# A change to a kernel

A Trainium2 kernel in raw Bass. Each change is traced through the code before it is run; then its result is given, and at the end why.

## The inputs

From the reference program:

~~~python
kernel_name = 'mk_adaln_d2_jaxref_r8_25bd88'
~~~

The reference program's inputs, by name, type and shape:

~~~text
L0_attn_x: float32 [8, 256, 128]
L0_attn_Wq: float32 [128, 128]
L0_attn_bq: float32 [128]
L0_attn_Wk: float32 [128, 128]
L0_attn_bk: float32 [128]
L0_attn_Wv: float32 [128, 128]
L0_attn_bv: float32 [128]
L0_attn_Wa: float32 [16, 128]
L0_attn_ba: float32 [16]
L0_attn_Wb: float32 [16, 128]
L0_attn_bb: float32 [16]
L0_attn_conv_q: float32 [128, 1, 4]
L0_attn_conv_k: float32 [128, 1, 4]
L0_attn_conv_v: float32 [128, 1, 4]
L0_attn_Wo: float32 [128, 128]
L0_attn_bo: float32 [128]
L0_ffn_rw1: float32 [128, 128]
L0_ffn_rb1: float32 [128]
L0_ffn_rw2: float32 [128, 8]
L0_ffn_rb2: float32 [8]
L0_ffn_we1: float32 [8, 128, 512]
L0_ffn_be1: float32 [8, 512]
L0_ffn_we2: float32 [8, 512, 128]
L0_ffn_be2: float32 [8, 128]
L0_c: float32 [8, 128]
L0_wmod: float32 [128, 768]
L1_attn_in_proj_w: float32 [144, 128]
L1_attn_conv_w: float32 [128, 1, 4]
L1_attn_conv_b: float32 [128]
L1_attn_w_base: float32 [16]
L1_attn_out_proj_w: float32 [128, 128]
L1_ffn_W_exp: float32 [128, 512]
L1_ffn_b_exp: float32 [512]
L1_ffn_up_weights: float32 [9, 256, 2, 2]
L1_ffn_up_bias: float32 [512]
L1_ffn_down_weights: float32 [9, 256, 2, 2]
L1_ffn_W_con: float32 [512, 128]
L1_ffn_b_con: float32 [128]
L1_ffn_down_bias: float32 [128]
L1_c: float32 [8, 128]
L1_wmod: float32 [128, 768]
~~~

## The kernel

This version passes the check below. Parts that the changes do not touch are left out, as marked.

~~~python
from contextlib import ExitStack
import numpy as np
import concourse.bass as bass
from concourse import mybir
from concourse.alu_op_type import AluOpType as ALU
P = 128
NB, SEQ = 8, 256
HEADS, DH = 16, 8
TWS = [32, 32, 64, 64, 64]
W = len(TWS)
T0 = [sum(TWS[:w]) for w in range(W + 1)]
TWM = max(TWS)
COLS = NB * TWM
CH = 4
HALF = 32
CPH = HALF // CH
C9 = CH + 1
H9 = NB * CPH * C9
HC = NB * HALF
BCM = COLS // CH
TAPS = 4
HALO = TAPS - 1
EXPERTS, HID = 8, 512
HT = HID // P
TTM = COLS // P
BW = 64
NV = SEQ // BW
EU = [(w, 0, NB) for w in range(W - 1)] + [(W - 1, 0, NB // 2), (W - 1, NB // 2, NB)]
# ... lines 29 to 37 left out
_w = [("bq", 1), ("bk", 1), ("bv", 1), ("ba", 1), ("bb", 1), ("bo", 1), ("rb1", 1),
      ("cq", TAPS), ("ck", TAPS), ("cv", TAPS), ("cx", TAPS), ("cb", 1), ("wbase", 1),
      ("be1", EXPERTS * HT), ("upb", HT), ("bcon", 1), ("downb", 1)]
# ... lines 41 to 46 left out
CONSTS = ["center", "mean", "headones", "ident"]
# ... lines 48 to 60 left out
def tiles(w):
    return ncols(w) // P
def batches(u):
    return EU[u][1:]
def etiles(u):
    w, a, b = EU[u]
    return range(a * TWS[w] // P, b * TWS[w] // P)
def mixed(u, e=0):
    return EXPERTS * sum(len(etiles(i)) for i in range(u)) + (e * len(etiles(u)) if e else 0)
def passes(w):
    return sum(EU[u][0] < w for u in range(len(EU)))
def expert_passes_for(s):
    v, _, b = SU[s]
    w = last_window(v)
    return passes(w) + sum(EU[u][0] == w and EU[u][1] < b for u in range(len(EU)))
# ... lines 76 to 100 left out
def program(nc, xT, mats, consts, cols, cT, wmod, wo_rep, rw2, rb2, be2, we1, we2, lower, w_exp,
            w_con, fold_mats, outT):
    ctx = ExitStack()
    with ctx:
        def sb(name, *shape):
            return ctx.enter_context(nc.sbuf_tensor(name, list(shape), fp32))
        def sem(name):
            return ctx.enter_context(nc.semaphore(name))
        x = sb("x", P, NB, SEQ)
        M = sb("M", P, len(MATS), P)
        C = sb("C", P, len(CONSTS), P)
# ... lines 112 to 119 left out
        rw2s = sb("rw2s", P, EXPERTS)
        rb2s = sb("rb2s", P, EXPERTS)
        be2s = sb("be2s", EXPERTS, P)
        we1s = sb("we1s", P, EXPERTS, HID)
        we2s = sb("we2s", P, EXPERTS, HT, P)
        low = sb("low", P, EXPERTS, EXPERTS)
        sq = sb("sq", P, COLS)
        rs = sq
        hf = sb("hf", P, NB, TWM + 1)
        h2 = [sb(f"h2{i}", P, COLS) for i in range(2)]
        hS0 = sb("hS", P, COLS)
        p = sb("p", P, 3, TWM // HALF * NB, HALF + HALO)
        ag = [sb(f"ag{i}", P, COLS) for i in range(2)]
        bg = sb("bg", P, COLS)
        G = [sb(f"G{j}", P, BCM, CH - j) for j in range(CH)]
        krep = [sb(f"krep{i}", P, DH, HC) for i in range(2)]
        wrep = [sb(f"wrep{i}", P, DH + 1, H9) for i in range(2)]
        wm = wrep[1][:, 0:6, :].rearrange("p a n -> p (a n)")[:, 0:12 * P].rearrange("p (l n) -> p l n", l=2)
        NA = 8
        A9 = [sb(f"A9{i}", P, DH, NB, C9) for i in range(NA)]
        NH_ = 8
        H = [sb(f"H{i}", P, DH + 1, NB, C9) for i in range(NH_)]
# ... lines 142 to 148 stand in the diff
        XX = sb("XX", P, 2, BCM, C9)
        QS = sb("QS", P, DH, HC)
        zb = sb("zb", P, 4, COLS)
        c3 = y = zb[:, 0:3, :]
        KK = zb
        norm2 = sb("norm2", P, 2, COLS)
        sq2 = nrm = tx = norm2
        kb = bg
        ssdb = sb("ssdb", P, 4, COLS)
        EE0 = sb("EE", P, NB, BW)
        last4 = krep[0][:, :, :].rearrange("p e n -> p (e n)").rearrange("p (a n) -> p a n", a=4)
        last2 = krep[1][:, :, :].rearrange("p e n -> p (e n)").rearrange("p (a n) -> p a n", a=4)
        hS1 = last2[:, 0, :]
        EE1 = last2[:, 1, :].rearrange("p (b t) -> p b t", b=NB)
        lg = sb("lg", P, TTM, EXPERTS)
        rank = sb("rank", P, TTM, EXPERTS)
        lmax = sb("lmax", P, TTM)
        ls = sb("ls", P, TTM, EXPERTS)
        ex = ls
        exm = sb("exm", P, TTM, EXPERTS)
        den = sb("den", P, TTM)
        rden = sb("rden", P, TTM)
        gate = [sb(f"gate{i}", P, TTM, EXPERTS) for i in range(2)]
        hidb = sb("hid", P, 2 * HT, COLS)
        hid = [hidb[:, i * HT:(i + 1) * HT, :] for i in range(2)]
        acc = [sb(f"acc{i}", P, TTM, P) for i in range(2)]
        gt = sb("gt", P, TTM, EXPERTS, EXPERTS)
        eq = sb("eq", P, TTM, EXPERTS, EXPERTS)
# ... lines 177 to 270 left out
        s_bo_done = sem("bo_done")
        s_r1_mm = sem("r1_mm")
        s_r1_done = sem("r1_done")
        s_lg_mm = sem("lg_mm")
        s_lg_done = sem("lg_done")
        s_lmax_done = sem("lmax_done")
        s_ls_done = sem("ls_done")
        s_ex_done = sem("ex_done")
        s_cmp_done = sem("cmp_done")
        s_route_q = sem("route_q")
        s_rank_done = sem("rank_done")
        s_exm_done = sem("exm_done")
        s_den_done = sem("den_done")
        s_rden_done = sem("rden_done")
# ... lines 285 to 292 stand in the diff
        s_acc_done = sem("acc_done")
        s_yT_mm = sem("yT_mm")
        s_yg_done = sem("yg_done")
        s_skip_done = sem("skip_done")
        s_gdb_done = sem("gdb_done")
        s_shift_done = sem("shift_done")
        s_x2_done = sem("x2_done")
        s_in_mm = sem("in_mm")
        s_dec_mm = sem("dec_mm")
        s_halo_done = sem("halo_done")
        s_xi_done = sem("xi_done")
        s_a_raw = sem("a_raw")
        s_ac_done = sem("ac_done")
        s_xc_tap = sem("xc_tap")
# ... lines 307 to 337 left out
        def pb(name, *shape):
            return ctx.enter_context(nc.psum_tensor(name, list(shape), fp32))
# ... lines 340 to 342 left out
        psB = pb("psB", P, COLS)
        psF = [pb(f"psF{i}", P, COLS) for i in range(2)]
        psS = [pb(f"psS{i}", P, COLS) for i in range(2)]
# ... lines 346 to 350 left out
        def cst(name):
            return C[:, CONSTS.index(name), :]
# ... lines 353 to 402 left out
        def var_bank(key):
            return "F0" if key in (("ssd", LASTS[1]), ("ffn", LASTS[1])) else "B"
        def ssd_banks(u):
            return ("S0", "S1") if u == LASTS[1] else ("X0", "X1")
        def up_bank(u, k):
            return f"F{k % 2}" if u == LASTS[1] else f"X{k % 2}"
        def conv_bank(u):
            return "F1" if u == LASTS[1] else "B"
        def back_bank(u):
            return "S0" if u + 1 == len(EU) else "X0"
        def Gw(n, j):
            return G[j][:, 0:ncols(n) // CH, :]
        bank = {"B": psB, "F0": psF[0], "F1": psF[1], "S0": psS[0], "S1": psS[1], "X0": X0, "X1": X1}
# ... lines 416 to 421 left out
        def _(sp):
            def loads():
                off = 0
                for n in range(W):
# ... lines 426 to 432 left out
                    if n == 0:
                        sp.dma_start(C[:, 1:, :], consts[:, 1:, :]).then_inc(s_const_in, 16)
# ... lines 435 to 444 left out
                sp.dma_start(be2s[:, :], be2).then_inc(s_exp_in, 16)
# ... lines 446 to 458 left out
            def spread_solved(h):
# ... lines 460 to 466 left out
                at, end = i * HC // CH, (i + 1) * HC // CH
                for e in range(DH):
                    sp.dma_start(wrep[h % 2][:, e, :], XX[e::DH, 1, at:end, :].rearrange("p g i -> p (g i)").unsqueeze(1).broadcast_to(
                        [HEADS, DH, H9])).then_inc(s_wrep_in[h % 2], 16)
                sp.dma_start(wrep[h % 2][:, DH, :], XX[:, 0, at:end, :].rearrange(
# ... lines 472 to 513 left out
        def _(pe):
            mm = nc.tensor.matmul
            read = {}
            def free(name):
                if name in read:
                    pe.wait_ge(*read[name])
            def center(key):
# ... lines 521 to 534 left out
                free(name)
                mm(bank[name][:, 0:k], cst("center"), src, start=True, stop=True).then_inc(s_ln_c, 1)
                read[name] = s_ln_n1, n + 1
            def variance(key):
# ... lines 539 to 544 left out
                free(name)
                mm(bank[name][:, 0:k], cst("mean"), sq[:, 0:k], start=True, stop=True).then_inc(s_ln_v, 1)
                read[name] = s_ln_log, n + 1
            def first_modulation():
                pe.wait_ge(s_csil_done, 1)
                pe.wait_ge(s_mod_in, 16)
                for i in range(2):
                    last = mm(X0[:, i * NB:(i + 1) * NB], wm[:, 0, i * P:(i + 1) * P], csil[:, 0, :], start=True, stop=True)
                last.then_inc(s_mod_mm, 1)
                read["X0"] = s_mod_scale, 2
            def modulation():
                pe.wait_ge(s_fold_in, 64)
                free("X1")
                for j in range(2, 12):
                    l, i = j // 6, j % 6
                    last = mm(X1[:, j * NB:(j + 1) * NB], wm[:, l, i * P:(i + 1) * P], csil[:, l, :], start=True, stop=True)
                last.then_inc(s_mod_mm, 1)
                read["X1"] = s_mod_read, 1
            def project(n, i):
# ... lines 564 to 568 left out
                free(name)
                if n == 0 and i == 3:
                    pe.wait_ge(s_rest_in, 16)
                if i < 3:
                    a, b = tokens_of_ln(n)
                    mm(bank[name][:, 0:NB * (b - a)], m(("wq", "wk", "wv")[i]), hf[:, :, a - T0[n]:b - T0[n]], start=True,
                       stop=True).then_inc(s_proj_mm, 1)
                    read[name] = s_p_done, 3 * n + i + 1
                else:
                    if n > 0:
                        pe.wait_ge(s_hf_carry, n)
                    mm(bank[name][:, 0:ncols(n)], m(("wa", "wb")[i - 3]), by_half(hf[:, :, 0:TWS[n]]), start=True,
                       stop=True).then_inc(s_proj_mm, 1)
                    read[name] = s_gate_raw, 2 * n + i - 2
            def square_sums(n, i):
                name = pair_banks(n)[i]
                pe.wait_ge(s_l2_sq, n + 1)
                free(name)
                mm(bank[name][:, 0:ncols(n)], cst("mean"), sq2[:, i, 0:ncols(n)], start=True, stop=True).then_inc(s_l2_mm, 1)
                read[name] = s_l2_root, 2 * n + i + 1
            def key_products(n, g):
# ... lines 590 to 593 left out
                free(name)
                k = sum((CH - 1 - j) * ncols(n) // CH for j in js)
                mm(bank[name][:, 0:k], cst("headones"), KK[:, g, 0:k], start=True, stop=True).then_inc(s_kk_mm, 1)
                read[name] = s_mj_done, made
# ... lines 598 to 606 left out
            def fold_up(i):
                maps = fold_operands(2 * i)
                free("X0")
                free("X1")
                for k in range(HT):
                    partners = [k] if len(maps) == 1 else [k, k ^ (1 << (i - 7))]
                    for a, (L, o) in enumerate(zip(maps, partners)):
                        first, final = a == 0, a == len(maps) - 1
                        if i < STAGES - 1:
                            last = mm(psM[:, k // 2, (k % 2) * (P + 1):(k % 2 + 1) * (P + 1)], L[:, k, :], wxT[:, o, :],
                                      start=first, stop=final)
                        else:
                            last = mm(psM[:, 0, k * P:(k + 1) * P], wxT[:, o, 0:P], L[:, k, :], start=first, stop=final)
                if i == STAGES - 1:
                    for k in range(HT):
                        for a, (L, o) in enumerate(zip(maps, [k, k ^ 2])):
                            last = mm(psM[:, 1, k:k + 1], L[:, k, :], wxT[:, o, P:P + 1], start=(a == 0), stop=(a == 1))
                last.then_inc(s_fold_mm, 1)
                read["X0"] = read["X1"] = s_fold_out, 2 * i + 1
            def fold_down(i):
                s = STAGES - 1 - i
                maps = fold_operands(2 * i + 1)
                free("F0")
                for k in range(HT):
                    partners = [k] if len(maps) == 1 else [k, k ^ (1 << (s - 7))]
                    for a, (L, o) in enumerate(zip(maps, partners)):
                        last = mm(psF[0][:, k * P:(k + 1) * P], L[:, k, :], wc[:, o, :], start=(a == 0),
                                  stop=(a == len(maps) - 1))
                last.then_inc(s_fold_mm, 1)
                read["F0"] = s_fold_out, 2 * i + 2
            def attn_out(h):
                w = [w for w in range(W) if h in halves(w)][0]
                at = (h - T0[w] // HALF) * HC
# ... lines 640 to 642 left out
                free("B")
                for e in range(DH):
                    last = mm(psB[:, at:at + HC], worep[:, e, :], QS[:, e, :], start=(e == 0), stop=(e == DH - 1))
                last.then_inc(s_attn_mm, 1)
                read["B"] = (s_x1_done, h + 1) if h in DIRECT else (s_ao_done, h + 1 - sum(i < h for i in DIRECT))
            def router(w):
                pe.wait_ge(s_ln_h, LN["moe", w] + 1)
                free("B")
                mm(psB[:, 0:ncols(w)], m("rw1"), h2[w % 2][:, 0:ncols(w)], start=True, stop=True).then_inc(s_r1_mm, 1)
                read["B"] = s_r1_done, w + 1
            def logits(w):
                pe.wait_ge(s_r1_done, w + 1)
                free("B")
                for t in range(tiles(w)):
                    last = mm(psB[:, t * EXPERTS:(t + 1) * EXPERTS], r1[:, t * P:(t + 1) * P], rw2s[:, :], start=True, stop=True)
                last.then_inc(s_lg_mm, 1)
                read["B"] = s_lg_done, w + 1
            def gate_rows(w):
                pe.wait_ge(s_gate_done, w + 1)
                free("B")
                for t in range(tiles(w)):
# ... lines 664 to 676 stand in the diff
                name = f"F{n % 2}"
                if e == 0 and k == 0:
                    if u == 0:
                        pe.wait_ge(s_we1_in, 16)
                    pe.wait_ge(s_ln_h, LN["moe", w] + 1)
                free(name)
                mm(bank[name][:, 0:(b - a) * TWS[w]], we1s[:, e, k * P:(k + 1) * P], h2[w % 2][:, a * TWS[w]:b * TWS[w]], start=True,
                   stop=True).then_inc(s_hid_mm, 1)
                read[name] = s_hid_done, n + 1
            def second(u, e, t):
                n = EXPERTS * u + e
                name = f"S{n % 2}"
                if t == 0:
                    if n == 0:
                        pe.wait_ge(s_we2_in, 16)
                    pe.wait_ge(s_hid_done, HT * (n + 1))
                    free(name)
                    read[name] = s_acc_done, mixed(u, e + 1)
                for k in range(HT):
                    last = mm(bank[name][:, t * P:(t + 1) * P], hid[n % 2][:, k, t * P:(t + 1) * P],
                              we2s[:, e, k, :], start=(k == 0), stop=(k == HT - 1))
# ... lines 698 to 708 stand in the diff
                name = ssd_banks(u)[0]
                pe.wait_ge(s_ln_h, LN["ssd", u] + 1)
                free(name)
                mm(bank[name][:, 0:scols(u)], m("win"), hs(u), start=True, stop=True).then_inc(s_in_mm, 1)
                read[name] = s_xi_done, u + 1
            def ssd_steps(u):
                name = ssd_banks(u)[1]
                pe.wait_ge(s_ln_h, LN["ssd", u] + 1)
                free(name)
                mm(bank[name][:, 0:scols(u)], m("wdec"), hs(u), start=True, stop=True).then_inc(s_dec_mm, 1)
                read[name] = s_a_raw, u + 1
            def ssd_conv(u):
                name = conv_bank(u)
                _, a, b = SU[u]
# ... lines 723 to 725 left out
                free(name)
                for j in range(TAPS):
                    last = mm(bank[name][:, 0:scols(u)], taps[:, j, :], xi[:, a:b, j:j + BW], start=(j == 0), stop=(j == TAPS - 1))
                last.then_inc(s_conv_mm, 1)
                read[name] = s_gx_done, u + 1
            def ssd_out(u):
                name = ssd_banks(u)[0]
                pe.wait_ge(s_yn_done, u + 1)
                free(name)
                mm(bank[name][:, 0:scols(u)], m("wout"), wide(u, 3), start=True, stop=True).then_inc(s_out_mm, 1)
                read[name] = s_x3_done, u + 1
            def ffn_up(u, k):
                name = up_bank(u, k)
                pe.wait_ge(s_ln_h, LN["ffn", u] + 1)
                free(name)
                mm(bank[name][:, 0:scols(u)], wx[:, k * P:(k + 1) * P], hs(u), start=True, stop=True).then_inc(s_u_mm, 1)
                read[name] = s_u_done, HT * u + k + 1
            def ffn_down(u):
                name = ssd_banks(u)[0]
                free(name)
                for k in range(HT):
                    pe.wait_ge(s_u_done, HT * u + k + 1)
                    last = mm(bank[name][:, 0:scols(u)], wc[:, k, :], wide(u, k), start=(k == 0), stop=(k == HT - 1))
# ... lines 749 to 756 stand in the diff
            center(("front", 1))
            for i in range(0, 5):
                project(0, i)
            variance(("front", 1))
            modulation()
            square_sums(0, 0)
            square_sums(0, 1)
            fold_up(0)
            project(1, 0)
            project(1, 1)
            fold_down(0)
            project(1, 2)
            key_products(0, 0)
            key_products(0, 1)
# ... lines 771 to 800 left out
            fold_down(8)
            center(("front", 3))
            first(0, 0, 0)
            first(0, 0, 1)
            router(0)
            first(0, 0, 2)
            first(0, 0, 3)
            logits(0)
            first(0, 1, 0)
            first(0, 1, 1)
            second(0, 0, 0)
            first(0, 1, 2)
            second(0, 0, 1)
            gate_rows(0)
# ... lines 815 to 821 stand in the diff
            variance(("front", 3))
            square_sums(2, 0)
            square_sums(2, 1)
            second(0, 1, 1)
            first(0, 3, 0)
            second(0, 2, 0)
            second(0, 2, 1)
            project(3, 0)
            for i in range(1, 4):
                first(0, 3, i)
            key_products(2, 0)
            key_products(2, 1)
            first(0, 4, 0)
            first(0, 4, 1)
# ... lines 836 to 862 left out
            project(3, 4)
            second(0, 6, 1)
            first(0, 7, 2)
            first(0, 7, 3)
            first(1, 0, 0)
            first(1, 0, 1)
            second(0, 7, 0)
            first(1, 0, 2)
            first(1, 0, 3)
            second(0, 7, 1)
            first(1, 1, 0)
            first(1, 1, 1)
            second(1, 0, 0)
            second(1, 0, 1)
# ... lines 877 to 888 stand in the diff
            first(1, 3, 0)
            attn_out(2)
            first(1, 3, 1)
            first(1, 3, 2)
            variance(("front", 4))
            square_sums(3, 0)
            square_sums(3, 1)
            second(1, 2, 0)
            second(1, 2, 1)
            first(1, 3, 3)
            first(1, 4, 0)
            first(1, 4, 1)
            second(1, 3, 0)
            first(1, 4, 2)
# ... lines 903 to 932 left out
            project(4, 4)
            first(2, 0, 0)
            logits(2)
            for i in range(1, 4):
                first(2, 0, i)
            second(1, 7, 0)
            second(1, 7, 1)
            first(2, 1, 0)
            second(2, 0, 0)
            second(2, 0, 1)
            first(2, 1, 1)
            first(2, 1, 2)
            second(2, 0, 2)
# ... lines 946 to 957 stand in the diff
            first(2, 3, 0)
            second(2, 1, 2)
            variance(("ssd", 0))
            square_sums(4, 0)
            first(2, 3, 1)
            second(2, 1, 3)
            second(2, 2, 0)
            square_sums(4, 1)
            first(2, 3, 2)
            second(2, 2, 1)
            second(2, 2, 2)
            attn_out(4)
            first(2, 3, 3)
# ... lines 971 to 1021 left out
            second(2, 7, 3)
            first(3, 1, 0)
            first(3, 1, 1)
            for i in range(0, 3):
                second(3, 0, i)
            first(3, 1, 2)
            ffn_up(0, 0)
            ffn_up(0, 1)
            first(3, 1, 3)
            first(3, 2, 0)
            second(3, 0, 3)
            ffn_up(0, 2)
            ffn_up(0, 3)
            second(3, 1, 0)
# ... lines 1036 to 1045 stand in the diff
            second(3, 1, 3)
            first(3, 3, 1)
            center(("ssd", 1))
            first(3, 3, 2)
            second(3, 2, 0)
            variance(("ssd", 1))
            for i in range(1, 4):
                second(3, 2, i)
            attn_out(6)
            first(3, 3, 3)
            ssd_steps(1)
            first(3, 4, 0)
            ssd_in(1)
            second(3, 3, 0)
# ... lines 1060 to 1088 left out
            center(("ffn", 1))
            router(4)
            first(3, 7, 2)
            variance(("ffn", 1))
            first(3, 7, 3)
            second(3, 6, 1)
            second(3, 6, 2)
            logits(4)
            second(3, 6, 3)
            second(3, 7, 0)
            second(3, 7, 1)
            first(4, 0, 0)
            second(3, 7, 2)
            for i in range(0, 4):
# ... lines 1103 to 1118 stand in the diff
            second(4, 0, 1)
            first(4, 2, 0)
            second(4, 1, 0)
            first(4, 2, 1)
            first(4, 2, 2)
            second(4, 1, 1)
            first(4, 2, 3)
            ssd_steps(2)
            ssd_in(2)
            first(4, 3, 0)
            first(4, 3, 1)
            second(4, 2, 0)
            second(4, 2, 1)
            first(4, 3, 2)
# ... lines 1133 to 1242 left out
        def _(act):
# ... lines 1244 to 1251 left out
            def load_center():
                nc.scalar.dma_start(C[:, 0, :], consts[:, 0, :]).then_inc(s_center_in, 16)
# ... lines 1254 to 1261 left out
            def ln_square(key):
# ... lines 1263 to 1267 left out
                nc.scalar.activation(sq[:, 0:k], bank[ln_bank(key)][:, 0:k], ACT.Square).then_inc(s_ln_sq, 1)
            def ln_scale(key):
# ... lines 1270 to 1275 left out
                nc.scalar.activation(rs[:, 0:k], bank[var_bank(key)][:, 0:k], ACT.Ln, bias=eps[:, 0:1]).then_inc(s_ln_log, 1)
# ... lines 1277 to 1291 left out
            def projected(n, i):
                a, b = tokens_of_ln(n)
                ps = bank[proj_banks(n)[i]]
# ... lines 1295 to 1297 left out
                if i < 3:
# ... lines 1299 to 1301 left out
                    at = a - T0[n] + HALO - 1
                    ps = ps[:, 0:NB * k].rearrange("p (b t) -> p b t", b=NB)
                    last = len(halves(n)) - 1
                    if last == 1:
                        nc.scalar.activation(p[:, i, 0:NB, at:at + HALF], ps[:, :, 0:HALF], ACT.Silu,
                                             bias=pc(("bq", "bk", "bv")[i])).then_inc(s_p_first, 1)
                    nc.scalar.activation(p[:, i, last * NB:(last + 1) * NB, at:at + k - last * HALF], ps[:, :, last * HALF:],
# ... lines 1309 to 1325 left out
            def halo(n):
                act.wait_ge(s_p_done, 3 * (n + 1))
                act.wait_ge(s_p_first, 3 * pairs(n + 1))
                nc.scalar.activation(p[:, :, NB:2 * NB, 0:HALO], p[:, :, 0:NB, HALF:HALF + HALO], ACT.Copy).then_inc(s_p_halo, 1)
            def first_tap(n, i):
# ... lines 1331 to 1335 left out
                nc.scalar.activation(rows(y[:, i, 0:ncols(n)]), p[:, i, 0:nrows(n), 0:HALF], ACT.Copy,
# ... lines 1337 to 1348 left out
            def norms(n):
# ... lines 1350 to 1352 left out
                for i, name in enumerate(pair_banks(n)):
                    nc.scalar.activation(nrm[:, i, 0:k], bank[name][:, 0:k], ACT.Ln, bias=eps[:, 3:4],
# ... lines 1355 to 1362 left out
                act.wait_ge(s_l2_log, 2 * n + 2)
                nc.scalar.activation(nrm[:, :, 0:k], nrm[:, :, 0:k], ACT.Exp, scale=-1.0).then_inc(s_l2_rn, 1)
            def folded(q):
                act.wait_ge(s_fold_mm, q + 1)
                if q % 2:
                    nc.scalar.activation(wc[:, :, :].rearrange("p t n -> p (t n)"), psF[0][:, :], ACT.Copy).then_inc(s_fold_out, 1)
                elif q < 2 * STAGES - 2:
                    nc.scalar.activation(wxT[:, :, :].rearrange("p (a t) n -> p a (t n)", a=2), psM[:, :, 0:2 * (P + 1)],
                                         ACT.Copy).then_inc(s_fold_out, 1)
                else:
                    nc.scalar.activation(wx[:, :], psM[:, 0, :], ACT.Copy)
                    nc.scalar.activation(ubr[:, :], psM[:, 1, 0:HT], ACT.Copy).then_inc(s_fold_out, 1)
            def attn_branch(h):
                w = [w for w in range(W) if h in halves(w)][0]
# ... lines 1377 to 1383 stand in the diff
                k = ncols(w)
                table(ACT.Silu)
                act.wait_ge(s_r1_mm, w + 1)
                act.wait_ge(s_x1_done, T0[w + 1] // HALF)
                nc.scalar.activation(r1[:, 0:k], psB[:, 0:k], ACT.Silu, bias=pc("rb1")).then_inc(s_r1_done, 1)
            def route_exp(w):
                table(LN_EXP)
                act.wait_ge(s_ls_done, w + 1)
                nc.scalar.activation(ex[:, 0:tiles(w), :], ls[:, 0:tiles(w), :], ACT.Exp).then_inc(s_ex_done, 1)
# ... lines 1393 to 1408 stand in the diff
                n = HT * x_ + k
                c = (b - a) * TWS[w]
                table(ACT.Silu)
                act.wait_ge(s_hid_mm, n + 1)
                if x_ > 1 and k == 0:
                    act.wait_ge(s_eo_mm, x_ - 1)
                nc.scalar.activation(hid[x_ % 2][:, k, 0:c], psF[n % 2][:, 0:c], ACT.Silu,
                                     bias=pc("be1", HT * e + k)).then_inc(s_hid_done, 1)
            def ssd_in(u):
                act.wait_ge(s_in_mm, u + 1)
                act.wait_ge(s_halo_done, u + 1)
                nc.scalar.activation(xi[:, SU[u][1]:SU[u][2], HALO:], ut(bank[ssd_banks(u)[0]][:, 0:scols(u)]),
                                     ACT.Copy).then_inc(s_xi_done, 1)
            def ssd_tap(u):
# ... lines 1423 to 1429 left out
            def ssd_steps(u):
# ... lines 1431 to 1433 left out
                nc.scalar.activation(wide(u, 1), bank[ssd_banks(u)[1]][:, 0:scols(u)], ACT.Copy,
# ... lines 1435 to 1458 left out
            def ffn_act(u, k):
# ... lines 1460 to 1465 left out
                nc.scalar.activation(wide(u, k), bank[up_bank(u, k)][:, 0:scols(u)], ACT.Gelu,
# ... lines 1467 to 1524 left out
            folded(17)
            hidden(0, 0, 0)
            hidden(0, 0, 1)
            routed(0)
            hidden(0, 0, 2)
            hidden(0, 0, 3)
            hidden(0, 1, 0)
            hidden(0, 1, 1)
            route_exp(0)
            hidden(0, 1, 2)
            convolved(2)
            hidden(0, 1, 3)
            gate_rows(0)
            hidden(0, 2, 0)
# ... lines 1539 to 1545 stand in the diff
            norms(2)
            inverse_norms(2)
            modulate(("front", 3))
            hidden(0, 3, 0)
            hidden(0, 3, 1)
            projected(3, 0)
            hidden(0, 3, 2)
            hidden(0, 3, 3)
            projected(3, 1)
            projected(3, 2)
            hidden(0, 4, 0)
            halo(3)
            first_tap(3, 0)
            hidden(0, 4, 1)
# ... lines 1560 to 1570 left out
            hidden(0, 6, 0)
            modulate(("moe", 1))
            hidden(0, 6, 1)
            hidden(0, 6, 2)
            routed(1)
            hidden(0, 6, 3)
            hidden(0, 7, 0)
            hidden(0, 7, 1)
            route_exp(1)
            hidden(0, 7, 2)
            hidden(0, 7, 3)
            hidden(1, 0, 0)
            hidden(1, 0, 1)
            projected(3, 3)
# ... lines 1585 to 1596 stand in the diff
            hidden(1, 2, 2)
            squares(3)
            hidden(1, 2, 3)
            hidden(1, 3, 0)
            attn_branch(2)
            hidden(1, 3, 1)
            ln_scale(("front", 4))
            norms(3)
            inverse_norms(3)
            hidden(1, 3, 2)
            hidden(1, 3, 3)
            for i in range(0, 4):
                hidden(1, 4, i)
            modulate(("front", 4))
            for i in range(0, 4):
                hidden(1, 5, i)
# ... lines 1613 to 1621 left out
            hidden(1, 7, 0)
            modulate(("moe", 2))
            hidden(1, 7, 1)
            hidden(1, 7, 2)
            projected(4, 2)
            routed(2)
            hidden(1, 7, 3)
            halo(4)
            first_tap(4, 0)
            first_tap(4, 1)
            for i in range(0, 4):
                hidden(2, 0, i)
            first_tap(4, 2)
            route_exp(2)
# ... lines 1636 to 1648 stand in the diff
            ln_scale(("ssd", 0))
            hidden(2, 3, 0)
            hidden(2, 3, 1)
            norms(4)
            inverse_norms(4)
            hidden(2, 3, 2)
            hidden(2, 3, 3)
            hidden(2, 4, 0)
            modulate(("ssd", 0))
            for i in range(1, 4):
                hidden(2, 4, i)
            hidden(2, 5, 0)
            hidden(2, 5, 1)
            ssd_steps(0)
# ... lines 1663 to 1683 left out
            routed(3)
            hidden(2, 7, 3)
            hidden(3, 0, 0)
            ln_square(("ffn", 0))
            hidden(3, 0, 1)
            ln_scale(("ffn", 0))
            route_exp(3)
            hidden(3, 0, 2)
            hidden(3, 0, 3)
            modulate(("ffn", 0))
            for i in range(0, 3):
                hidden(3, 1, i)
            ffn_act(0, 0)
            ffn_act(0, 1)
# ... lines 1698 to 1709 stand in the diff
            ln_scale(("ssd", 1))
            hidden(3, 3, 2)
            modulate(("ssd", 1))
            attn_branch(6)
            hidden(3, 3, 3)
            ssd_steps(1)
            hidden(3, 4, 0)
            ssd_in(1)
            ssd_tap(1)
            for i in range(1, 4):
                hidden(3, 4, i)
            hidden(3, 5, 0)
            hidden(3, 5, 1)
            ssd_decay(1)
# ... lines 1724 to 1731 left out
            hidden(3, 6, 1)
            ssd_norm(1)
            ln_scale(("moe", 4))
            hidden(3, 6, 2)
            hidden(3, 6, 3)
            modulate(("moe", 4))
            hidden(3, 7, 0)
            hidden(3, 7, 1)
            ln_square(("ffn", 1))
            routed(4)
            ln_scale(("ffn", 1))
            hidden(3, 7, 2)
            hidden(3, 7, 3)
            modulate(("ffn", 1))
# ... lines 1746 to 1762 stand in the diff
            hidden(4, 2, 2)
            hidden(4, 2, 3)
            ssd_steps(2)
            hidden(4, 3, 0)
            ssd_in(2)
            ssd_tap(2)
            for i in range(1, 4):
                hidden(4, 3, i)
            hidden(4, 4, 0)
            hidden(4, 4, 1)
            ssd_gate(2)
            ssd_decay(2)
            ssd_shifted(2)
            hidden(4, 4, 2)
# ... lines 1777 to 1834 left out
        def _(dve):
# ... lines 1836 to 1864 left out
            def ln(key):
# ... lines 1866 to 1871 left out
                if kind == "moe" and i > 1:
                    dve.wait_ge(s_hid_mm, HT * EXPERTS * passes(i - 1))
# ... lines 1874 to 1882 left out
                v_.tensor_tensor(out, bank[ln_bank(key)][:, 0:k].rearrange("p (b t) -> p b t", b=nb),
# ... lines 1884 to 1948 left out
            def key_pairs(n, g):
# ... lines 1950 to 1954 left out
                at = 0
                for j in PACK[g]:
                    i = CH - 1 - j
                    v_.tensor_tensor(KK[:, g, at:at + bc * i].rearrange("p (g i) -> p g i", i=i), b3[:, :, j + 1:],
                                     k3[:, :, j:j + 1].broadcast_to([P, bc, i]), ALU.mult).then_inc(s_kk_done, 1)
                    at += bc * i
# ... lines 1961 to 1968 left out
            def couple(n, g):
# ... lines 1970 to 1972 left out
                at = 0
                ps = bank[pair_banks(n)[g % 2]]
                for j in PACK[g]:
                    k = CH - 1 - j
                    v_.tensor_tensor(Gw(n, j)[:, :, 1:], ps[:, at:at + bc * k].rearrange("p (g i) -> p g i", i=k),
                                    Gw(n, j)[:, :, 1:], ALU.mult).then_inc(s_mj_done, 1)
                    at += bc * k
# ... lines 1980 to 2023 left out
                v_.tensor_tensor(T9[:, 0:DH, :, 1:], kv, delta.unsqueeze(1).broadcast_to([P, DH, NB, CH]),
                                ALU.mult).then_inc(s_outer_done, 1)
            def chunk_scan(w, i):
                g = chunks(w)[i]
                dve.wait_ge(s_outer_done, g + 1)
                dve.wait_ge(s_a9_done, g + 1)
                if g - NH_ + 1 > 0:
                    dve.wait_ge(s_qs_done, g - NH_ + 1)
                v_.tensor_tensor_scan(H[g % NH_][:, 0:DH, :, :].rearrange("p e b i -> p (e b i)"),
                                     A9[g % NA][:, :, :, :].rearrange("p e b i -> p (e b i)"),
                                     T9[:, 0:DH, :, :].rearrange("p e b i -> p (e b i)"), 0.0, ALU.mult, ALU.add).then_inc(s_scan_done, 1)
            def mix(u, e, t):
                w = EU[u][0]
# ... lines 2037 to 2046 stand in the diff
            def routing(w):
                t_ = tiles(w)
                return lg[:, 0:t_, :], ls[:, 0:t_, :], rank[:, 0:t_, :], exm[:, 0:t_, :], gt[:, 0:t_, :, :], eq[:, 0:t_, :, :]
            def route_logits(w):
                t_, lw = tiles(w), routing(w)[0]
                dve.wait_ge(s_lg_mm, w + 1)
                if w > 0:
                    dve.wait_ge(s_route_q, 2 * w)
                v_.tensor_tensor(lw, psB[:, 0:t_ * EXPERTS].rearrange("p (t e) -> p t e", e=EXPERTS),
                                rb2s[:, :].unsqueeze(1).broadcast_to([P, t_, EXPERTS]), ALU.add).then_inc(s_lg_done, 1)
            def route_max(w):
                dve.wait_ge(s_lg_done, w + 1)
                v_.tensor_reduce(lmax[:, 0:tiles(w)], routing(w)[0], AX.X, ALU.max).then_inc(s_lmax_done, 1)
            def route_shift(w):
                t_, (lw, ew) = tiles(w), routing(w)[0:2]
# ... lines 2062 to 2064 left out
                v_.tensor_tensor(ew, lw, lmax[:, 0:t_].unsqueeze(2).broadcast_to([P, t_, EXPERTS]), ALU.subtract).then_inc(s_ls_done, 1)
            def route_compare(w):
                t_ = tiles(w)
                dve.wait_ge(s_lg_done, w + 1)
                mine = lg[:, 0:t_, :].unsqueeze(3).broadcast_to([P, t_, EXPERTS, EXPERTS])
                other = lg[:, 0:t_, :].unsqueeze(2).broadcast_to([P, t_, EXPERTS, EXPERTS])
                v_.tensor_tensor(gt[:, 0:t_, :, :], other, mine, ALU.is_gt).then_inc(s_cmp_done, 1)
                v_.tensor_tensor(eq[:, 0:t_, :, :], other, mine, ALU.is_equal).then_inc(s_cmp_done, 1)
            def route_ties(w):
                t_, qw = tiles(w), routing(w)[5]
                dve.wait_ge(s_cmp_done, 2 * (w + 1))
                v_.tensor_tensor(qw.rearrange("p t a b -> p t (a b)"), qw.rearrange("p t a b -> p t (a b)"),
                                low[:, :, :].rearrange("p a b -> p (a b)").unsqueeze(1).broadcast_to([P, t_, EXPERTS * EXPERTS]),
# ... lines 2078 to 2091 left out
            def route_sum(w):
                dve.wait_ge(s_exm_done, w + 1)
                v_.tensor_reduce(den[:, 0:tiles(w)], routing(w)[3], AX.X, ALU.add).then_inc(s_den_done, 1)
            def route_inverse(w):
                dve.wait_ge(s_den_done, w + 1)
                v_.reciprocal(rden[:, 0:tiles(w)], den[:, 0:tiles(w)]).then_inc(s_rden_done, 1)
            def route_gate(w):
                t_ = tiles(w)
                dve.wait_ge(s_rden_done, w + 1)
                if w > 1:
                    dve.wait_ge(s_acc_done, mixed(passes(w - 1)))
                    dve.wait_ge(s_gT_mm, w - 1)
                v_.tensor_tensor(gate[w % 2][:, 0:t_, :], routing(w)[3], rden[:, 0:t_].unsqueeze(2).broadcast_to([P, t_, EXPERTS]),
# ... lines 2105 to 2110 left out
            def attn_residual(h):
                w = [w for w in range(W) if h in halves(w)][0]
                at = (h - T0[w] // HALF) * HC
                ps = bt(psB[:, at:at + HC])
# ... lines 2115 to 2122 left out
            def experts_residual(u):
                w, a, b = EU[u]
                dve.wait_ge(s_yT_mm, u + 1)
                dve.wait_ge(s_skip_done, w + 1)
                ps = bank[back_bank(u)][:, 0:(b - a) * TWS[w]].rearrange("p (b t) -> p b t", t=TWS[w])
# ... lines 2128 to 2180 left out
            def ssd_input(u):
                dve.wait_ge(s_ge_done, u + 1)
                if u in LASTS:
                    dve.wait_ge(s_conv_mm, 1 + LASTS.index(u))
                    v_.scalar_tensor_tensor(wide(u, 0), bank[conv_bank(u)][:, 0:scols(u)], pc("cb"), wide(u, 2), ALU.add, ALU.mult).then_inc(s_gx_done, 1)
# ... lines 2186 to 2234 left out
            def ssd_residual(u):
                _, a, b = SU[u]
                ps = ut(bank[ssd_banks(u)[0]][:, 0:scols(u)])
# ... lines 2238 to 2242 left out
            def ffn_residual(u):
                _, a, b = SU[u]
                ps = ut(bank[ssd_banks(u)[0]][:, 0:scols(u)])
# ... lines 2246 to 2909 left out
        def _(pool):
# ... lines 2911 to 2963 left out
            def key_pairs(n, g):
# ... lines 2965 to 2969 left out
                at = 0
                for j in PACK[g]:
                    i = CH - 1 - j
                    g_.tensor_tensor(KK[:, g, at:at + bc * i].rearrange("p (g i) -> p g i", i=i), b3[:, :, j + 1:],
                                     k3[:, :, j:j + 1].broadcast_to([P, bc, i]), ALU.mult).then_inc(s_kk_done, 1)
                    at += bc * i
# ... lines 2976 to 2990 left out
            def read_state(w, i):
# ... lines 2992 to 2997 left out
                at, c = i // CPH * HC, g % CPH
                q = bt(qn[w % 2][:, at:at + HC])[:, :, c * CH:(c + 1) * CH].unsqueeze(1).broadcast_to([P, DH, NB, CH])
                o = QS[:, :, :].rearrange("p e (b t) -> p e b t", b=NB)[:, :, :, c * CH:(c + 1) * CH]
                g_.tensor_tensor(o, H[g % NH_][:, 0:DH, :, 1:], q, ALU.mult).then_inc(s_qs_done, 1)
            def attn_gate(h):
                w = [w for w in range(W) if h in halves(w)][0]
                i = h - T0[w] // HALF
                b_ = bt(br[:, 0:ncols(w)])[:, :, i * HALF:(i + 1) * HALF]
# ... lines 3006 to 3014 left out
            def attn_residual(h):
                w = [w for w in range(W) if h in halves(w)][0]
                i = h - T0[w] // HALF
                b_ = bt(br[:, 0:ncols(w)])[:, :, i * HALF:(i + 1) * HALF]
# ... lines 3019 to 3033 left out
            def conv_taps():
                pool.wait_ge(s_const_in, 16)
                pool.wait_ge(s_col_in, 32)
                for j in range(TAPS):
                    g_.tensor_tensor(taps[:, j, :], cst("ident"), pc("cx", j).broadcast_to([P, P]), ALU.mult).then_inc(s_taps_set, 1)
# ... lines 3039 to 3229 left out
def kernel(**inputs):
# ... lines 3231 to 3244 left out
    cols = np.concatenate([
# ... lines 3246 to 3249 left out
        a["L0_ffn_be1"].reshape(EXPERTS * HT, P).T, a["L1_ffn_up_bias"].reshape(HT, P).T,
# ... lines 3251 to 3255 left out
    we2 = a["L0_ffn_we2"].reshape(EXPERTS, HT, P, P).transpose(2, 0, 1, 3)
    lower = np.tril(np.ones((EXPERTS, EXPERTS), f32), -1)
# ... lines 3258 to 3295 left out
~~~

## The check

Each version is built for the chip and then run in the instruction-level simulator with its race detector on. The run must end, and the outputs must be finite and agree with the reference within bounds. A version can fail by a data race, a semaphore race, a deadlock, NaN or inf, wrong values, a read of memory that it has not written, or a refusal by the build. The simulator fills memory that was never written with NaN and refuses most reads of bytes that still belong to an earlier tile. The race detector takes semaphore waits and drains, with what follows from them, as order. Queue order serves between TensorE's matmuls and transposes, except in the row-tile case below; on another engine it does not order a compute instruction's write after an earlier compute instruction's read, whatever the distance. It also counts as data races, when nothing orders them, two engines on one PSUM bank and 32-partition quadrant, reads included; two matmuls from different row tiles of one tiling mode into one bank and quadrant; and two Pool instructions in which different Q7 cores both read or both write the same 16 partitions, the cores being counted from each operand's start partition. A wait on an engine's compute instruction covers its earlier compute instructions. Most reads of SBUF or PSUM bytes last written under another tensor's name are refused, padding included.

## Change 1, to the kernel above

~~~diff
--- before.py
+++ after.py
@@ -142,7 +142,7 @@
         na = sb("na", P, BCM)
         br = sb("br", P, COLS)
         r1 = br
-        gateT = br[0:EXPERTS, :].rearrange("p (t n) -> p t n", t=TTM)
+        gateT = sb("gateT", EXPERTS, TTM, P)
         brS = sb("brS", P, COLS)
         qn = [sb(f"qn{i}", P, COLS) for i in range(2)]
         kn = sb("kn", P, COLS)
@@ -285,8 +285,6 @@
         s_gate_done = sem("gate_done")
         s_gT_mm = sem("gT_mm")
         s_gT_read = sem("gT_read")
-        s_acc0_mm = sem("acc0_mm")
-        s_acc0_done = sem("acc0_done")
         s_hid_mm = sem("hid_mm")
         s_hid_done = sem("hid_done")
         s_eo_mm = sem("eo_mm")
@@ -664,13 +662,6 @@
                     last = nc.tensor.transpose(psB[0:EXPERTS, t * P:(t + 1) * P], gate[w % 2][:, t, :], cst("ident"))
                 last.then_inc(s_gT_mm, 1)
                 read["B"] = s_gT_read, w + 1
-            def router_bias(w):
-                pe.wait_ge(s_gT_read, w + 1)
-                free("B")
-                for t in range(tiles(w)):
-                    last = mm(psB[:, t * P:(t + 1) * P], gateT[:, t, :], be2s[:, :], start=True, stop=True)
-                last.then_inc(s_acc0_mm, 1)
-                read["B"] = s_acc0_done, w + 1
             def first(u, e, k):
                 w, a, b = EU[u]
                 n = HT * (EXPERTS * u + e) + k
@@ -698,11 +689,14 @@
                 if t + 1 == len(etiles(u)):
                     last.then_inc(s_eo_mm, 1)
             def experts_back(u):
+                w = EU[u][0]
+                pe.wait_ge(s_gT_read, w + 1)
                 pe.wait_ge(s_acc_done, mixed(u + 1))
                 name = back_bank(u)
                 free(name)
                 for j, t in enumerate(etiles(u)):
-                    last = nc.tensor.transpose(bank[name][:, j * P:(j + 1) * P], acc[EU[u][0] % 2][:, t, :], cst("ident"))
+                    mm(bank[name][:, j * P:(j + 1) * P], acc[w % 2][:, t, :], cst("ident"), start=True, stop=False)
+                    last = mm(bank[name][:, j * P:(j + 1) * P], be2s[:, :], gateT[:, t, :], start=False, stop=True)
                 last.then_inc(s_yT_mm, 1)
                 read[name] = s_x2_done, u + 1
             def ssd_in(u):
@@ -749,8 +743,10 @@
                 last.then_inc(s_ffn_mm, 1)
                 read[name] = s_x4_done, u + 1
             def fill(i):
-                free(f"F{i % 2}")
-                mm(psF[i % 2][:, :], cst("ident"), C[:, :, :].rearrange("p a n -> p (a n)"), start=True, stop=True)
+                name = list(bank)[i % len(bank)]
+                parts = (4, 2)[i // len(bank) % 2]
+                free(name)
+                mm(bank[name][:, 0:parts * P], cst("ident"), C[:, 0:parts, :].rearrange("p a n -> p (a n)"), start=True, stop=True)
             center(("front", 0))
             variance(("front", 0))
             first_modulation()
@@ -815,7 +811,6 @@
             first(0, 1, 3)
             first(0, 2, 0)
             first(0, 2, 1)
-            router_bias(0)
             second(0, 1, 0)
             first(0, 2, 2)
             first(0, 2, 3)
@@ -877,12 +872,11 @@
             center(("front", 4))
             first(1, 1, 2)
             first(1, 1, 3)
-            gate_rows(1)
             first(1, 2, 0)
-            router_bias(1)
             second(1, 1, 0)
             first(1, 2, 1)
             experts_back(0)
+            gate_rows(1)
             first(1, 2, 2)
             second(1, 1, 1)
             first(1, 2, 3)
@@ -946,12 +940,11 @@
             first(2, 1, 3)
             first(2, 2, 0)
             second(2, 0, 3)
-            gate_rows(2)
             first(2, 2, 1)
             second(2, 1, 0)
-            router_bias(2)
             first(2, 2, 2)
             experts_back(1)
+            gate_rows(2)
             second(2, 1, 1)
             first(2, 2, 3)
             center(("ssd", 0))
@@ -1036,10 +1029,9 @@
             first(3, 2, 1)
             ffn_down(0)
             second(3, 1, 1)
-            gate_rows(3)
             first(3, 2, 2)
             experts_back(2)
-            router_bias(3)
+            gate_rows(3)
             second(3, 1, 2)
             first(3, 2, 3)
             first(3, 3, 0)
@@ -1103,16 +1095,13 @@
                 ffn_up(1, i)
             second(3, 7, 3)
             ffn_down(1)
-            first(4, 0, 1)
-            first(4, 0, 2)
-            gate_rows(4)
-            first(4, 0, 3)
+            for i in range(1, 4):
+                first(4, 0, i)
             first(4, 1, 0)
             experts_back(3)
-            first(4, 1, 1)
-            router_bias(4)
-            first(4, 1, 2)
-            first(4, 1, 3)
+            gate_rows(4)
+            for i in range(1, 4):
+                first(4, 1, i)
             center(("ssd", 2))
             second(4, 0, 0)
             variance(("ssd", 2))
@@ -1377,7 +1366,7 @@
                 i = h - T0[w] // HALF
                 act.wait_ge(s_attn_mm, h + 1)
                 if i == 0 and w > 0:
-                    act.wait_ge(s_acc0_mm, w)
+                    act.wait_ge(s_lg_mm, w)
                 nc.scalar.activation(bt(br[:, 0:ncols(w)])[:, :, i * HALF:(i + 1) * HALF], bt(psB[:, i * HC:(i + 1) * HC]),
                                      ACT.Identity, bias=pc("bo")).then_inc(s_ao_done, 1)
             def routed(w):
@@ -1393,16 +1382,10 @@
             def gate_rows(w):
                 t = tiles(w)
                 act.wait_ge(s_gT_mm, w + 1)
-                act.wait_ge(s_lg_mm, w + 1)
+                if w > 0:
+                    act.wait_ge(s_yT_mm, passes(w))
                 nc.scalar.activation(gateT[:, 0:t, :], psB[0:EXPERTS, 0:t * P].rearrange("e (t n) -> e t n", t=t),
                                      ACT.Copy).then_inc(s_gT_read, 1)
-            def router_bias(w):
-                t = tiles(w)
-                act.wait_ge(s_acc0_mm, w + 1)
-                if w > 1:
-                    act.wait_ge(s_yT_mm, passes(w - 1))
-                nc.scalar.activation(acc[w % 2][:, 0:t, :], psB[:, 0:t * P].rearrange("p (t n) -> p t n", t=t),
-                                     ACT.Copy).then_inc(s_acc0_done, 1)
             def hidden(u, e, k):
                 w, a, b = EU[u]
                 x_ = EXPERTS * u + e
@@ -1539,7 +1522,6 @@
             squares(2)
             hidden(0, 2, 1)
             ln_square(("front", 3))
-            router_bias(0)
             hidden(0, 2, 2)
             hidden(0, 2, 3)
             ln_scale(("front", 3))
@@ -1585,12 +1567,10 @@
             hidden(1, 0, 2)
             hidden(1, 0, 3)
             projected(3, 4)
-            for i in range(0, 3):
+            for i in range(0, 4):
                 hidden(1, 1, i)
             gate_rows(1)
-            hidden(1, 1, 3)
             hidden(1, 2, 0)
-            router_bias(1)
             convolved(3)
             hidden(1, 2, 1)
             ln_square(("front", 4))
@@ -1636,13 +1616,12 @@
             for i in range(0, 4):
                 hidden(2, 1, i)
             projected(4, 3)
+            gate_rows(2)
             hidden(2, 2, 0)
-            gate_rows(2)
             projected(4, 4)
             convolved(4)
             hidden(2, 2, 1)
             hidden(2, 2, 2)
-            router_bias(2)
             squares(4)
             ln_square(("ssd", 0))
             hidden(2, 2, 3)
@@ -1698,12 +1677,9 @@
             hidden(3, 1, 3)
             ffn_act(0, 2)
             ffn_act(0, 3)
-            hidden(3, 2, 0)
-            hidden(3, 2, 1)
             gate_rows(3)
-            hidden(3, 2, 2)
-            router_bias(3)
-            hidden(3, 2, 3)
+            for i in range(0, 4):
+                hidden(3, 2, i)
             hidden(3, 3, 0)
             ln_square(("ssd", 1))
             hidden(3, 3, 1)
@@ -1746,17 +1722,13 @@
             for i in range(0, 4):
                 ffn_act(1, i)
             route_exp(4)
-            for i in range(0, 3):
+            for i in range(0, 4):
                 hidden(4, 0, i)
-            gate_rows(4)
-            hidden(4, 0, 3)
-            hidden(4, 1, 0)
-            hidden(4, 1, 1)
-            router_bias(4)
-            hidden(4, 1, 2)
-            hidden(4, 1, 3)
+            for i in range(0, 4):
+                hidden(4, 1, i)
             ln_square(("ssd", 2))
             ln_scale(("ssd", 2))
+            gate_rows(4)
             hidden(4, 2, 0)
             hidden(4, 2, 1)
             modulate(("ssd", 2))
@@ -2037,10 +2009,14 @@
                 n = EXPERTS * u + e
                 at = etiles(u)[t]
                 if e == 0:
-                    dve.wait_ge(s_acc0_done, w + 1)
+                    if w > 1:
+                        dve.wait_ge(s_yT_mm, passes(w - 1))
                     dve.wait_ge(s_gate_done, w + 1)
-                else:
-                    dve.wait_ge(s_acc_done, mixed(u, e - 1) + t + 1)
+                    dve.wait_ge(s_eo_mm, n + 1)
+                    v_.tensor_scalar(acc[w % 2][:, at, :], psS[n % 2][:, t * P:(t + 1) * P], gate[w % 2][:, at, 0:1], None,
+                                     ALU.mult).then_inc(s_acc_done, 1)
+                    return
+                dve.wait_ge(s_acc_done, mixed(u, e - 1) + t + 1)
                 dve.wait_ge(s_eo_mm, n + 1)
                 v_.scalar_tensor_tensor(acc[w % 2][:, at, :], psS[n % 2][:, t * P:(t + 1) * P], gate[w % 2][:, at, e:e + 1],
                                        acc[w % 2][:, at, :], ALU.mult, ALU.add).then_inc(s_acc_done, 1)
~~~

### Trace

1. Hunks in order:
   - `gateT` leaves `br[0:EXPERTS]` for its own SBUF tensor [8, 4, 128].
   - Semaphores `s_acc0_mm` and `s_acc0_done` go.
   - PE `router_bias` (bank B, `be2s`) goes.
   - PE `experts_back` waits for `s_gT_read`. Each transpose becomes an identity matmul plus a bias matmul in `back_bank`.
   - `fill` walks all seven banks with 4 or 2 parts of C.
   - The PE schedule puts `gate_rows(1..4)` behind `experts_back(0..3)`.
   - ACT `attn_branch` waits for `s_lg_mm` instead of `s_acc0_mm`.
   - ACT `gate_rows` waits for `s_yT_mm`, and ACT `router_bias` goes.
   - The ACT schedule moves `gate_rows(1..4)`.
   - DVE `mix` with e=0 becomes a `tensor_scalar`, with an `s_yT_mm` wait for w>1.

2. `gateT` space and bytes. It takes 4*128*4 = 2048 bytes per partition, with the total not formable from the printed lines. Its writer is ACT `gateT[:, 0:t, :]` from `psB[0:EXPERTS, ...]`. Its reader is `experts_back`, behind `pe.wait_ge(s_gT_read, w + 1)`. For u=4 and u=5, w=4 and t runs 0..1 and 2..3, all written by one copy of 4 tiles. Written under its own name before the first read.

3. Does removing the acc0 waits leave `br` unguarded? `r1` still aliases `br`. The last PE reader of `r1` is `logits`, which increments `s_lg_mm`. `attn_branch` for window w waits for `s_lg_mm >= w`, so `logits(w-1)` is complete. The old later reader, the bias matmul on `gateT`, no longer touches `br`. `act.wait_ge(s_lg_mm, w)` closes it.

4. Is the new accumulation right? `mm(..., acc, ident, start=True)` gives acc.T, features by tokens. `mm(..., be2s[:, :], gateT[:, t, :], start=False)` has K=8 and gives be2.T times the gates, the same shape. `first_mm` clears the whole bank's bits, as the Trainium skill's PSUM page states. Column block j is then written, its bits set, and its bias added before the next start. Clearing bits afterwards leaves finished data alone. Both operands start at partition 0, so neither names a different row position. The sum equals the old seed plus the mix, up to rounding.

5. `mix` with e=0: `tensor_scalar` reads S0 after `s_eo_mm >= n+1` and gate 0 after `s_gate_done`. Overwriting acc for w=2 waits for `s_yT_mm >= passes(1)=1`, meaning `experts_back(0)` has read acc[0]. For w=3 the value is 2, and for w=4 it is 3. u=5 uses tiles 2..3, disjoint from u=4. For e=1 the wait is `mixed(u,0)+t+1`, which the e=0 instruction increments. Sound.

6. `fill` calls are in left-out lines, so its bank choices cannot be judged. The printed body calls `free(name)` before writing.

7. Window 1: can PE reach `experts_back(0)` while ACT sits at `gate_rows(1)`? ACT there has finished `hidden(1,1,3)`, so `s_hid_done` = 4*9+4 = 40. PE needs the following:
   - `first(1,2,0)`, n=40, bank F0: last reader n=38, needs 39. Met.
   - `second(1,1,0)`: needs `HT*(9+1)` = 40. Met. Its S1 needs `mixed(0,8)` = 16, from DVE.
   - `first(1,2,1)`, n=41, bank F1: last reader n=39, needs 40. Met.
   
   Then `experts_back(0)` and `gate_rows(1)` follow. The hidden counts allow it; the DVE order is left out.

8. Window 2: the same question. ACT order after the change is `hidden(2,1,0..3)`, `projected(4, 3)`, `gate_rows(2)`, `hidden(2, 2, 0)`. On reaching `gate_rows(2)`, `s_hid_done` is at most 4*17+3+1 = 72. `gate_rows(2)` waits for `s_gT_mm >= 3` and for `s_yT_mm >= passes(2)`. EU windows below 2 are u=0 and u=1, so passes(2)=2. Only `experts_back(1)` raises `s_yT_mm` from 1 to 2.

9. PE order for window 2 is `first(2, 2, 0)`, `second(2, 0, 3)`, `first(2, 2, 1)`, `second(2, 1, 0)`, `first(2, 2, 2)`, `experts_back(1)`, `gate_rows(2)`.
   - `first(2,2,0)`: n = 4*(16+2)+0 = 72, bank F0, sets `read["F0"] = s_hid_done, 73`.
   - `first(2,2,1)`: n=73, bank F1, waits for value 72. Met.
   - `second(2,1,0)`: n=17, waits for 4*18 = 72. Met.
   - `first(2,2,2)`: n=74, bank F0, and `free("F0")` waits for `s_hid_done >= 73`.
   
   Nothing between n=72 and n=74 rewrites `read["F0"]`: the seconds use S0 and S1, and the other first uses F1.

10. Who supplies 73? The only increment of `s_hid_done` is in `hidden`, once per call. The 73rd has x_=18, k=0, which is `hidden(2, 2, 0)`. On ACT it stands behind `gate_rows(2)`. The ACT queue is strict FIFO by the Trainium skill's TensorE page, and the wait is in ACT's own stream, so it cannot be passed. ACT waits for `experts_back(1)` and `gate_rows(2)` on PE, both queued behind `first(2,2,2)`. That matmul waits for `hidden(2,2,0)` on ACT. The cycle is closed.

11. Did the old order have it? PE `gate_rows(2)` stood before `first(2,2,1)`, and ACT `gate_rows(2)` stood after `hidden(2,2,0)` with no `s_yT_mm` wait. Neither edge of the cycle existed, so it is new.

12. Window 3 repeats it. PE runs `first(3,2,2)`, n=4*26+2=106, needing `s_hid_done >= 105` from `hidden(3,2,0)`, then `experts_back(2)`. ACT now has `gate_rows(3)`, waiting for `s_yT_mm >= 3`, ahead of `hidden(3,2,0)`. Window 4 is different: ACT `gate_rows(4)` comes after all of `hidden(4,1,*)`, so the F-bank counts do not block PE there.

13. The dataflow edits of steps 3 to 5 hold. The window-2 cycle uses only printed lines and is independent of timing. No earlier certain fault appeared, since windows 0 and 1 get through on the visible counts. The expected outcome is that PE and ACT stop for ever at `first(2,2,2)` and `gate_rows(2)`.

Verdict before the run: it deadlocks (chance of passing: 3 in 100).

### Result

The version deadlocked.

~~~text
DeadlockException: Deadlock detected!
simulate(): machine quiescent with 9 timeline(s) still parked — deadlock:
  Core 0: PE waits for ACT, ACT waits for PE.
  Core 0: PE is stuck at I-1039 (Matmult, kernel.py:674): hid_done (Sem207) is 72 and must be >= 73. ACT I-2663 (Activation, kernel.py:1398) would add 1, but comes 3 instructions after I-2659, where ACT is stuck; 119 more instructions would add to it.
  Core 0: ACT is stuck at I-2659 (EventSemaphore, just before kernel.py:1387): gT_mm (Sem204) is 2 and must be >= 3. PE I-1052 (Matmult, kernel.py:662) would add 1, but comes 10 instructions after I-1039, where PE is stuck; 2 more instructions would add to it.
  Core 0: SP is stuck at I-231 (EventSemaphore, just before kernel.py:455): kn_done (Sem169) is 4 and must be >= 5. PL I-5804 (TensorTensor, kernel.py:2920) would add 1, but comes 34 instructions after I-5741, where PL is stuck.
  Core 0: PL is stuck at I-5741 (EventSemaphore, just before kernel.py:2901): gates_done (Sem156) is 9 and must be >= 10. ACT I-2668 (Activation, kernel.py:1280) would add 1, but comes 6 instructions after I-2659, where ACT is stuck.
  Core 0: DVE is stuck at I-4204 (EventSemaphore, just before kernel.py:2105): yT_mm (Sem210) is 1 and must be >= 2. PE I-1046 (Matmult, kernel.py:699) would add 1, but comes 5 instructions after I-1039, where PE is stuck; 4 more instructions would add to it.
~~~

## Trying a fix

Step 10 found it: PE at `first(2,2,2)` has `hid_done` 72 of 73, while ACT at `gate_rows(2)` has `gT_mm` 2 of 3. Step 12 names window 3. `gate_rows(4)` also closes a cycle: `variance(("ssd", 2))` needs bank B released, yet `ln_scale(("ssd", 2))` precedes that release on ACT.

~~~diff
--- before.py
+++ after.py
@@ -1617,5 +1617,4 @@
                 hidden(2, 1, i)
             projected(4, 3)
-            gate_rows(2)
             hidden(2, 2, 0)
             projected(4, 4)
@@ -1623,4 +1622,5 @@
             hidden(2, 2, 1)
             hidden(2, 2, 2)
+            gate_rows(2)
             squares(4)
             ln_square(("ssd", 0))
@@ -1678,7 +1678,8 @@
             ffn_act(0, 2)
             ffn_act(0, 3)
+            for i in range(0, 3):
+                hidden(3, 2, i)
             gate_rows(3)
-            for i in range(0, 4):
-                hidden(3, 2, i)
+            hidden(3, 2, 3)
             hidden(3, 3, 0)
             ln_square(("ssd", 1))
@@ -1727,7 +1728,7 @@
             for i in range(0, 4):
                 hidden(4, 1, i)
+            gate_rows(4)
             ln_square(("ssd", 2))
             ln_scale(("ssd", 2))
-            gate_rows(4)
             hidden(4, 2, 0)
             hidden(4, 2, 1)
~~~

ACT now supplies counts 73 and 105 before `gate_rows(2)` and `gate_rows(3)`, which take the slots of the removed `router_bias` calls. `gate_rows(4)` frees bank B before the layer norm needs it. PE reaches each matching transpose without a later ACT result on the printed lines. The remaining risks are a left-out use of a bank, the `fill` calls and a race in the new accumulation that the deadlock hid. Chance of passing: 82 in 100.

The patched version passed the check.

The run confirms that all three windows finish with no race or wrong value; the patched version was not run on a chip. The patch cures the fault and keeps the change's dataflow, giving up only the early place of two ACT copies. No run tested a hunk alone. That `gate_rows(4)` "also closes a cycle" rests on a guess: `var_bank` gives "B" unless the key is `LASTS[1]`, which is left out, so that cycle is likely.

## Why change 1 failed

The rule comes from the code and the message: a wait hangs when the increments it still needs all stand behind an instruction that can run only after that wait, directly or through other engines. Before the change, ACT `gate_rows(2)` waited only for PE work queued ahead of `first(2, 2, 2)`.

A chip would hang too: the Trainium skill's TensorE page makes ACT strict FIFO and keeps MATMULs in order, and its debugging page lists unsatisfiable semaphore waits as a cause of hangs.

The trace in hindsight. The forecast of the trace was right. Steps 8 to 10 decided it, and their 72, 73 and 74 recount correctly. The message confirms step 13's "windows 0 and 1 get through": `gT_mm` is 2 and `yT_mm` is 1. Step 12's window 3 cycle is in the code, but the failing run stopped before it; the patched version lacks it. For window 4, step 12 tests only "F-bank counts" and leaves bank B open. There PE `center(("ssd", 2))` and `variance(("ssd", 2))` follow `gate_rows(4)`, and whichever uses B first waits for `s_gT_read`, which ACT gave only after `ln_scale(("ssd", 2))`. That is a third cycle if either uses B, which is likely but not certain, since `ln_bank` and `LASTS` are left out. Step 6 rested on left-out `fill` calls, and step 7 left the DVE order open; the passing run bears out both for the patched version.

To carry over. When a change adds or moves a wait on one engine, or moves the instruction that satisfies it on another, list every wait queued ahead of that instruction, and check that none needs an increment that stands behind the changed wait, directly or through a further engine. If the changed wait guards the evacuation of a PSUM bank, check the same for the bank's next users.
